# A change to a kernel

A Trainium2 kernel in Tile for eight cores. Each change is traced through the code before it is run; then its result is given, and at the end why.

## The inputs

From the reference program:

~~~python
kernel_name = 'mk_audio_tower_d1_tok_audfeat512_r4_da5b27'
~~~

The reference program's inputs, by name, type and shape, before any split over the cores:

~~~text
x: bfloat16 [32, 750, 128]
L0_tok_W: bfloat16 [2048, 128]
L0_tok_b: bfloat16 [128]
L0_tok_gamma: bfloat16 [128]
L0_tok_beta: bfloat16 [128]
L0_attn_gamma: bfloat16 [128]
L0_attn_w_qkv: bfloat16 [128, 1536]
L0_attn_b_qkv: bfloat16 [1536]
L0_attn_w_a: bfloat16 [128, 512]
L0_attn_b_a: bfloat16 [512]
L0_attn_w_out: bfloat16 [512, 128]
L0_attn_b_out: bfloat16 [128]
L0_ffn_router_w: bfloat16 [16, 128]
L0_ffn_router_b: bfloat16 [16]
L0_ffn_w1: bfloat16 [16, 512, 128]
L0_ffn_b1: bfloat16 [16, 512]
L0_ffn_w2: bfloat16 [16, 128, 512]
L0_ffn_b2: bfloat16 [16, 128]
~~~

## The kernel

This version passes the check below.

~~~python
from concourse import mybir
import concourse.bass as bass
BF = mybir.dt.bfloat16
F32 = mybir.dt.float32
U32 = mybir.dt.uint32
ACT = mybir.ActivationFunctionType
OP = mybir.AluOpType
AX = mybir.AxisListType
B, N, D, H, E, FF = 4, 92, 128, 8, 16, 512
T = B * N
TT = [(0, 128), (128, 128), (256, 112)]
EPS = 1e-5
def input_shard_spec():
    return {"x": (("core_a", "core_b", "hbm"), None, None)}
def kernel(tc, ins, outs):
    nc = tc.nc
    out = outs[0]
    pe, dve, act, pool, sp = nc.tensor, nc.vector, nc.scalar, nc.gpsimd, nc.sync
    with tc.sbuf_pool(name="sb", bufs=1) as sb, tc.psum_pool(name="ps", bufs=1) as ps:
        x = ins["x"][:].flatten_outer_dims()
        x_row = [0, 750, 1500, 2248]
        x_off = [0, 0, 0, 2]
        xT = [sb.tile([128, 1, 752], BF, name=f"xT{b}") for b in range(B)]
        w_tok = [sb.tile([128, 4, D], BF, name=f"wtok{i}") for i in range(4)]
        w_src = ins["L0_tok_W"][:].rearrange("(t d) e -> d t e", d=128)
        vec = sb.tile([82, 128], BF, name="vec")
        wa = sb.tile([128, 512], BF, name="wa")
        wqkv = sb.tile([128, 1536], BF, name="wqkv")
        wout = sb.tile([128, 4, 128], BF, name="wout")
        rwT = sb.tile([128, 1, 16], BF, name="rwT")
        w1T = sb.tile([128, 1, E * FF], BF, name="w1T")
        w2T = sb.tile([128, 4, E * D], BF, name="w2T")
        gam = sb.tile([128, 128], BF, name="gam")
        bet = sb.tile([128, 128], BF, name="bet")
        bout = sb.tile([128, 128], BF, name="bout")
        rb = sb.tile([128, E], BF, name="rb")
        bv = sb.tile([1, 512], BF, name="bv")
        b2 = sb.tile([E, 128], BF, name="b2")
        for i in range(4):
            sp.dma_start_transpose(out=xT[i][:], in_=x[x_row[i]:x_row[i] + 752, :])
            act.dma_start(out=w_tok[i][:], in_=w_src[:, 4 * i:4 * i + 4, :])
        bqkv = ins["L0_attn_b_qkv"]
        act.dma_start(out=vec[0:1, :], in_=ins["L0_tok_b"][:].rearrange("(r p) -> r p", p=128))
        act.dma_start(out=vec[1:2, :], in_=ins["L0_attn_gamma"][:].rearrange("(r p) -> r p", p=128))
        act.dma_start(out=vec[2:10, :], in_=bqkv[0:1024].rearrange("(r p) -> r p", p=128))
        act.dma_start(out=vec[10:14, :], in_=ins["L0_attn_b_a"][:].rearrange("(r p) -> r p", p=128))
        act.dma_start(out=vec[14:78, :], in_=ins["L0_ffn_b1"][:].rearrange("e (c p) -> (e c) p", p=128))
        def bcast(name):
            return ins[name][:].rearrange("(o e) -> o e", o=1).broadcast_to([128, ins[name].shape[0]])
        pool.dma_start(out=gam[:], in_=bcast("L0_tok_gamma"))
        pool.dma_start(out=bet[:], in_=bcast("L0_tok_beta"))
        sp.dma_start(out=wa[:], in_=ins["L0_attn_w_a"][:])
        sp.dma_start(out=wqkv[:], in_=ins["L0_attn_w_qkv"][:])
        pool.dma_start(out=bv[:], in_=bqkv[1024:1536].rearrange("(o e) -> o e", o=1))
        pool.dma_start(out=bout[:], in_=bcast("L0_attn_b_out"))
        pool.dma_start(out=rb[:], in_=bcast("L0_ffn_router_b"))
        pool.dma_start(out=b2[:], in_=ins["L0_ffn_b2"][:])
        sp.dma_start(out=wout[:], in_=ins["L0_attn_w_out"][:].rearrange("(c p) e -> p c e", p=128))
        sp.dma_start_transpose(out=rwT[:], in_=ins["L0_ffn_router_w"][:])
        sp.dma_start_transpose(out=w1T[:], in_=ins["L0_ffn_w1"][:].flatten_outer_dims())
        sp.dma_start_transpose(out=w2T[:], in_=ins["L0_ffn_w2"][:].flatten_outer_dims())
        ident = sb.tile([128, 128], BF, name="ident")
        ones = sb.tile([1, 128], BF, name="ones")
        mask = sb.tile([N, N], F32, name="mask")
        iota = sb.tile([128, E], F32, name="iota")
        half = sb.tile([128, N], F32, name="half")
        pool.memset(ident[:], 0.0)
        pool.affine_select(out=ident[:], in_=ident[:], compare_op=OP.not_equal, fill=1.0, base=0,
                           pattern=[[-1, 128]], channel_multiplier=1)
        pool.memset(mask[:], 0.125)
        pool.affine_select(out=mask[:], in_=mask[:], compare_op=OP.is_ge, fill=0.0, base=0,
                           pattern=[[1, N]], channel_multiplier=-1)
        pool.iota(iota[:], pattern=[[1, E]], base=0, channel_multiplier=0, allow_small_or_imprecise_dtypes=True)
        pool.memset(ones[:], 1.0)
        pool.memset(half[:], 0.5)
        mhalf = sb.tile([128, 3], F32, name="mhalf")
        pool.memset(mhalf[:], -0.5)
        cols = sb.tile([128, 82], F32, name="cols")
        v_ps = ps.tile([128, 128], BF, tag="tr", bufs=2, name="v_ps")
        pe.transpose(v_ps[:, 0:78], vec[0:78, :], ident[0:78, 0:78])
        dve.tensor_copy(cols[:, 0:78], v_ps[:, 0:78])
        ba_half = sb.tile([128, 4], F32, name="ba_half")
        dve.tensor_scalar(ba_half[:], cols[:, 10:14], 0.5, None, op0=OP.mult)
        def big(name):
            return ps.tile([128, 512], F32, tag="big", bufs=4, name=name)
        hT = sb.tile([128, T], BF, name="hT")
        for b in range(B):
            p = big("tok")
            for t in range(16):
                o = x_off[b] + t
                rhs = xT[b][:, 0, o:o + 8 * (N - 1) + 1:8]
                pe.matmul(p[:, 0:N], lhsT=w_tok[t // 4][:, t % 4, :], rhs=rhs, start=(t == 0), stop=(t == 15))
            act.activation(hT[:, b * N:(b + 1) * N], p[:, 0:N], ACT.Gelu, bias=cols[:, 0:1])
        mv1 = sb.tile([128, 3, 2], F32, name="mv1")
        mv2 = sb.tile([128, 3, 2], F32, name="mv2")
        sc = sb.tile([128, 3, 4], F32, name="sc")
        h = sb.tile([128, 3, 128], F32, name="h")
        hn = sb.tile([128, 3, 128], F32, name="hn")
        hb = sb.tile([128, 3, 128], F32, name="hb")
        xn = sb.tile([128, 3, 128], BF, name="xn")
        xnT = sb.tile([128, T], BF, name="xnT")
        def stats(mv, src, i, m):
            st = sb.tile([128, 6], F32, tag="st", bufs=3, name="st")
            dve.bn_stats(st[0:m, :], src)
            dve.bn_aggr(mv[0:m, i, :], st[0:m, :])
        def rsqrt(dst, src, k, op, m):
            pool.tensor_scalar(dst, src, k, None, op0=op)
            pool.tensor_tensor(dst, dst, mhalf[0:m, 0:1], op=OP.pow)
        for i, (o, m) in enumerate(TT):
            tp = ps.tile([128, 128], BF, tag="tr", bufs=2, name="tp")
            pe.transpose(tp[0:m, :], hT[:, o:o + m], ident[:])
            stats(mv1, tp[0:m, :], i, m)
            rsqrt(sc[0:m, i, 0:1], mv1[0:m, i, 1:2], EPS, OP.add, m)
            dve.tensor_scalar(hn[0:m, i, :], tp[0:m, :], mv1[0:m, i, 0:1], sc[0:m, i, 0:1],
                              op0=OP.subtract, op1=OP.mult)
            dve.tensor_tensor(hn[0:m, i, :], hn[0:m, i, :], gam[0:m, :], op=OP.mult)
            dve.tensor_tensor(h[0:m, i, :], hn[0:m, i, :], bet[0:m, :], op=OP.add)
            pool.tensor_tensor(hb[0:m, i, :], h[0:m, i, :], bout[0:m, :], op=OP.add)
            stats(mv2, h[0:m, i, :], i, m)
            s = sc[0:m, i, :]
            rsqrt(s[:, 0:1], mv2[0:m, i, 1:2], EPS, OP.add, m)
            dve.scalar_tensor_tensor(s[:, 1:2], mv2[0:m, i, 1:2], s[:, 0:1], s[:, 0:1], op0=OP.mult, op1=OP.mult)
            rsqrt(s[:, 2:3], s[:, 1:2], 1e-24 / 128.0, OP.max, m)
            dve.tensor_tensor(s[:, 3:4], s[:, 2:3], s[:, 0:1], op=OP.mult)
            dve.tensor_scalar(xn[0:m, i, :], h[0:m, i, :], mv2[0:m, i, 0:1], s[:, 3:4],
                              op0=OP.subtract, op1=OP.mult)
            tq = ps.tile([128, 128], BF, tag="tr", bufs=2, name="tq")
            pe.transpose(tq[:, 0:m], xn[0:m, i, :], ident[0:m, 0:m])
            act.activation(xnT[:, o:o + m], tq[:, 0:m], ACT.Copy, scale=cols[:, 1:2])
        v = sb.tile([N, B, 512], BF, name="v")
        for b in range(B):
            p = big("v")
            pe.matmul(p[0:N, :], lhsT=xnT[:, b * N:(b + 1) * N], rhs=wqkv[:, 1024:1536], start=True, stop=False)
            pe.matmul(p[0:N, :], lhsT=ones[:, 0:N], rhs=bv[:], start=False, stop=True)
            act.activation(v[:, b, :], p[0:N, :], ACT.Copy)
        oT = sb.tile([128, 4, T], BF, name="oT")
        for c in range(4):
            cs = slice(c * 128, (c + 1) * 128)
            pa = big("pa")
            pe.matmul(pa[:, 0:T], lhsT=wa[:, cs], rhs=xnT[:], start=True, stop=True)
            u = sb.tile([128, T], F32, tag="u", bufs=2, name="u")
            act.activation(u[:], pa[:, 0:T], ACT.Tanh, bias=ba_half[:, c:c + 1], scale=0.5)
            dve.tensor_scalar(u[:], u[:], 1.0, 2e-10, op0=OP.add, op1=OP.max)
            A = sb.tile([128, T], F32, tag="A", bufs=2, name="A")
            for b in range(B):
                bs = slice(b * N, (b + 1) * N)
                dve.tensor_tensor_scan(A[:, bs], u[:, bs], half[:], 1.0, op0=OP.mult, op1=OP.mult)
            Ac = sb.tile([128, T], F32, tag="Ac", bufs=2, name="Ac")
            dve.tensor_scalar(Ac[:], A[:], 1e-8, None, op0=OP.max)
            dve.reciprocal(Ac[:], Ac[:])
            pq = big("pq")
            pe.matmul(pq[:, 0:T], lhsT=wqkv[:, c * 128:(c + 1) * 128], rhs=xnT[:], start=True, stop=True)
            qs = sb.tile([128, T], BF, tag="qs", bufs=2, name="qs")
            dve.scalar_tensor_tensor(qs[:], pq[:, 0:T], cols[:, 2 + c:3 + c], A[:], op0=OP.add, op1=OP.mult)
            pk = big("pk")
            pe.matmul(pk[:, 0:T], lhsT=wqkv[:, 512 + c * 128:512 + (c + 1) * 128], rhs=xnT[:], start=True, stop=True)
            ks = sb.tile([128, T], BF, tag="ks", bufs=2, name="ks")
            dve.scalar_tensor_tensor(ks[:], pk[:, 0:T], cols[:, 6 + c:7 + c], Ac[:], op0=OP.add, op1=OP.mult)
            at = []
            for hh in range(2):
                r = slice(hh * 64, (hh + 1) * 64)
                sp_ = big("sim")
                for b in range(B):
                    bs = slice(b * N, (b + 1) * N)
                    pe.matmul(sp_[0:N, bs], lhsT=ks[r, bs], rhs=qs[r, bs], start=True, stop=True)
                a_ = sb.tile([N, B, N], BF, tag="attn", bufs=4, name="attn")
                dve.tensor_tensor(a_[:], sp_[0:N, 0:T].rearrange("p (b n) -> p b n", b=B),
                                  mask[:].rearrange("p (o n) -> p o n", o=1).broadcast_to([N, B, N]), op=OP.mult)
                at.append(a_)
            po = ps.tile([128, 512], F32, tag="y", bufs=2, name="po")
            for hh in range(2):
                hd = 2 * c + hh
                for b in range(B):
                    pe.matmul(po[hh * 64:(hh + 1) * 64, b * N:(b + 1) * N], lhsT=v[:, b, hd * 64:(hd + 1) * 64],
                              rhs=at[hh][:, b, :], start=True, stop=True)
            act.activation(oT[:, c, :], po[:, 0:T], ACT.Copy)
        h2 = sb.tile([128, 3, 128], F32, name="h2")
        acc = sb.tile([128, 3, 128], F32, name="acc")
        xt = sb.tile([128, 3, 128], BF, name="xt")
        xtT = sb.tile([128, T], BF, name="xtT")
        mv3 = sb.tile([128, 3, 2], F32, name="mv3")
        rs3 = sb.tile([128, 3, 1], F32, name="rs3")
        g = sb.tile([128, 3, E], F32, name="g")
        for i, (o, m) in enumerate(TT):
            p = ps.tile([128, 512], F32, tag="y", bufs=2, name="proj")
            for c in range(4):
                pe.matmul(p[0:m, 0:128], lhsT=oT[:, c, o:o + m], rhs=wout[:, c, :], start=(c == 0), stop=(c == 3))
            dve.tensor_tensor(h2[0:m, i, :], p[0:m, 0:128], hb[0:m, i, :], op=OP.add)
            stats(mv3, h2[0:m, i, :], i, m)
            rsqrt(rs3[0:m, i, :], mv3[0:m, i, 1:2], EPS, OP.add, m)
            dve.tensor_scalar(xt[0:m, i, :], h2[0:m, i, :], mv3[0:m, i, 0:1], rs3[0:m, i, :],
                              op0=OP.subtract, op1=OP.mult)
            tq = ps.tile([128, 128], BF, tag="tr", bufs=2, name="tq2")
            pe.transpose(tq[:, 0:m], xt[0:m, i, :], ident[0:m, 0:m])
            act.activation(xtT[:, o:o + m], tq[:, 0:m], ACT.Copy)
        gb = sb.tile([128, 3, E], BF, name="gb")
        gT = sb.tile([E, 3, 128], BF, name="gT")
        for i, (o, m) in enumerate(TT):
            lp = ps.tile([128, 512], F32, tag="y", bufs=2, name="lp")
            pe.matmul(lp[0:m, 0:E], lhsT=xtT[:, o:o + m], rhs=rwT[:, 0, :], start=True, stop=True)
            lg = sb.tile([128, E], F32, tag="lg", bufs=2, name="lg")
            dve.tensor_tensor(lg[0:m, :], lp[0:m, 0:E], rb[0:m, :], op=OP.add)
            m8 = sb.tile([128, 8], F32, tag="m8", bufs=2, name="m8")
            i8 = sb.tile([128, 8], U32, tag="i8", bufs=2, name="i8")
            f8 = sb.tile([128, 8], F32, tag="f8", bufs=2, name="f8")
            dve.max(m8[0:m, :], lg[0:m, :])
            dve.max_index(i8[0:m, :], m8[0:m, :], lg[0:m, :])
            dve.tensor_copy(f8[0:m, :], i8[0:m, :])
            nm = sb.tile([128, 1], F32, tag="nm", bufs=2, name="nm")
            dve.tensor_scalar(nm[0:m, :], m8[0:m, 0:1], -0.5, None, op0=OP.mult)
            pr = sb.tile([128, E], F32, tag="pr", bufs=2, name="pr")
            ssum = sb.tile([128, 1], F32, tag="ssum", bufs=2, name="ssum")
            th = sb.tile([128, E], F32, tag="th", bufs=2, name="th")
            act.activation(th[0:m, :], lg[0:m, :], ACT.Tanh, bias=nm[0:m, :], scale=0.5)
            dve.tensor_scalar(pr[0:m, :], th[0:m, :], -1.0, 1.0, op0=OP.mult, op1=OP.add)
            dve.reciprocal(pr[0:m, :], pr[0:m, :])
            dve.scalar_tensor_tensor(pr[0:m, :], th[0:m, :], 1.0, pr[0:m, :], op0=OP.add, op1=OP.mult)
            dve.tensor_reduce(ssum[0:m, :], pr[0:m, :], axis=AX.X, op=OP.add)
            dve.reciprocal(ssum[0:m, :], ssum[0:m, :])
            e1 = sb.tile([128, E], F32, tag="e1", bufs=2, name="e1")
            dve.tensor_scalar(e1[0:m, :], iota[0:m, :], f8[0:m, 0:1], None, op0=OP.is_equal)
            dve.scalar_tensor_tensor(e1[0:m, :], iota[0:m, :], f8[0:m, 1:2], e1[0:m, :], op0=OP.is_equal, op1=OP.add)
            dve.scalar_tensor_tensor(g[0:m, i, :], e1[0:m, :], ssum[0:m, :], pr[0:m, :], op0=OP.mult, op1=OP.mult)
            dve.tensor_copy(gb[0:m, i, :], g[0:m, i, :])
            tg = ps.tile([128, 128], BF, tag="tr", bufs=2, name="tg")
            pe.transpose(tg[0:E, 0:m], gb[0:m, i, :], ident[0:m, 0:m])
            dve.tensor_copy(gT[:, i, 0:m], tg[0:E, 0:m])
            bp = ps.tile([128, 512], F32, tag="y", bufs=2, name="bp")
            pe.matmul(bp[0:m, 0:128], lhsT=gT[:, i, 0:m], rhs=b2[:], start=True, stop=True)
            dve.tensor_tensor(acc[0:m, i, :], bp[0:m, 0:128], h2[0:m, i, :], op=OP.add)
        NB = 3
        hbuf = [sb.tile([128, 4, 384], BF, name=f"hbuf{k}") for k in range(NB)]
        for k in range(NB):
            pool.memset(hbuf[k][:, :, T:384], 0.0)
        mine = sb.tile([128, 3, 128], BF, name="mine")
        pool.memset(mine[96:128, 2, :], 0.0)
        for e in range(E):
            hx = hbuf[e % NB]
            for c in range(4):
                p = big("ph")
                pe.matmul(p[:, 0:T], lhsT=w1T[:, 0, e * FF + c * 128:e * FF + (c + 1) * 128], rhs=xtT[:],
                          start=True, stop=True)
                act.activation(hx[:, c, 0:T], p[:, 0:T], ACT.Gelu, bias=cols[:, 14 + 4 * e + c:15 + 4 * e + c])
            y = ps.tile([128, 512], F32, tag="y", bufs=2, name="y")
            for i, (o, m) in enumerate(TT):
                for c in range(4):
                    pe.matmul(y[:, i * 128:(i + 1) * 128], lhsT=hx[:, c, o:o + 128],
                              rhs=w2T[:, c, e * D:(e + 1) * D], start=(c == 0), stop=(c == 3))
                dst = acc if e < E - 1 else mine
                dve.scalar_tensor_tensor(dst[0:m, i, :], y[0:m, i * 128:(i + 1) * 128], g[0:m, i, e:e + 1],
                                         acc[0:m, i, :], op0=OP.mult, op1=OP.add)
        every = sb.tile([128, 8, 3, 128], BF, name="every")
        with tc.collective(replica_groups=[list(range(8))], shared_outs=[every[:]], sems=1) as cc:
            (recv,) = cc.sems
            cc.remote_dma_broadcast_einops(every[:].rearrange("p r i d -> p r (i d)"),
                                           mine[:].rearrange("p i d -> p (i d)"), remote_sem=recv,
                                           repeat="R p f -> S p R f")
            cc.wait_inc(recv, 16, acquire=[every[:]])
        of = out[:].rearrange("(r b) n d -> r (b n) d", r=8)
        sp.dma_start(out=of[:, 0:128, :].rearrange("r p d -> p r d"), in_=every[:, :, 0, :])
        act.dma_start(out=of[:, 128:256, :].rearrange("r p d -> p r d"), in_=every[:, :, 1, :])
        sp.dma_start(out=of[:, 256:T, :].rearrange("r p d -> p r d"), in_=every[0:112, :, 2, :])
~~~

## The check

Each version is built for the chip and then run in the instruction-level simulator with its race detector on. The run must end, and the outputs must be finite and agree with the reference within bounds. A version can fail by a data race, a semaphore race, a deadlock, NaN or inf, wrong values, a read of memory that it has not written, or a refusal by the build. The simulator fills memory that was never written with NaN and refuses most reads of bytes that still belong to an earlier tile. Tile gives a tile its slot at its first write; tiles of one tag take their slots in the order in which the code first writes them, while other ready work may be reordered; a deadlock over slots is found when the kernel is built.

## Change 1, to the kernel above

~~~diff
--- before.py
+++ after.py
@@ -1,3 +1,4 @@
+import contextlib
 from concourse import mybir
 import concourse.bass as bass
 BF = mybir.dt.bfloat16
@@ -6,94 +7,133 @@
 ACT = mybir.ActivationFunctionType
 OP = mybir.AluOpType
 AX = mybir.AxisListType
+ENG = mybir.EngineType
 B, N, D, H, E, FF = 4, 92, 128, 8, 16, 512
 T = B * N
+HT = T // 2
 TT = [(0, 128), (128, 128), (256, 112)]
 EPS = 1e-5
+LOG_1E10 = 23.025850929840455
+WG = 4
+GC = E * FF // WG
 def input_shard_spec():
     return {"x": (("core_a", "core_b", "hbm"), None, None)}
 def kernel(tc, ins, outs):
     nc = tc.nc
     out = outs[0]
     pe, dve, act, pool, sp = nc.tensor, nc.vector, nc.scalar, nc.gpsimd, nc.sync
-    with tc.sbuf_pool(name="sb", bufs=1) as sb, tc.psum_pool(name="ps", bufs=1) as ps:
+    with contextlib.ExitStack() as ctx:
+        sb = ctx.enter_context(tc.sbuf_pool(name="sb", bufs=1))
+        ps = ctx.enter_context(tc.psum_pool(name="ps", bufs=1))
+        ctx.enter_context(tc.manual_schedule(engines={ENG.Activation, ENG.Pool, ENG.SP, ENG.PE, ENG.DVE}))
+        def big(name, dt=F32):
+            return ps.tile([128, 512 if dt == F32 else 1024], dt, tag="big", bufs=6, name=name)
         x = ins["x"][:].flatten_outer_dims()
         x_row = [0, 750, 1500, 2248]
         x_off = [0, 0, 0, 2]
         xT = [sb.tile([128, 1, 752], BF, name=f"xT{b}") for b in range(B)]
-        w_tok = [sb.tile([128, 4, D], BF, name=f"wtok{i}") for i in range(4)]
+        w_tok = [sb.tile([128, 8, D], BF, name=f"wtok{i}") for i in range(2)]
         w_src = ins["L0_tok_W"][:].rearrange("(t d) e -> d t e", d=128)
-        vec = sb.tile([82, 128], BF, name="vec")
         wa = sb.tile([128, 512], BF, name="wa")
         wqkv = sb.tile([128, 1536], BF, name="wqkv")
         wout = sb.tile([128, 4, 128], BF, name="wout")
         rwT = sb.tile([128, 1, 16], BF, name="rwT")
-        w1T = sb.tile([128, 1, E * FF], BF, name="w1T")
-        w2T = sb.tile([128, 4, E * D], BF, name="w2T")
-        gam = sb.tile([128, 128], BF, name="gam")
-        bet = sb.tile([128, 128], BF, name="bet")
-        bout = sb.tile([128, 128], BF, name="bout")
-        rb = sb.tile([128, E], BF, name="rb")
-        bv = sb.tile([1, 512], BF, name="bv")
+        w1T = [sb.tile([128, 1, GC], BF, name=f"w1T{k}") for k in range(WG)]
+        w1b = [sb.tile([127, GC], BF, name=f"w1b{k}") for k in range(WG)]
+        w1p = [sb.tile([128, FF], BF, name=f"w1p{e}") for e in range(E)]
+        w2T = [sb.tile([128, 4, E * D // WG], BF, name=f"w2T{k}") for k in range(WG)]
         b2 = sb.tile([E, 128], BF, name="b2")
+        rows = {}
+        def row(eng, name):
+            n = ins[name].shape[0]
+            rows[name] = sb.tile([1, n], BF, name="row_" + name)
+            eng.dma_start(out=rows[name][:], in_=ins[name][:].rearrange("(o e) -> o e", o=1))
         for i in range(4):
             sp.dma_start_transpose(out=xT[i][:], in_=x[x_row[i]:x_row[i] + 752, :])
-            act.dma_start(out=w_tok[i][:], in_=w_src[:, 4 * i:4 * i + 4, :])
-        bqkv = ins["L0_attn_b_qkv"]
-        act.dma_start(out=vec[0:1, :], in_=ins["L0_tok_b"][:].rearrange("(r p) -> r p", p=128))
-        act.dma_start(out=vec[1:2, :], in_=ins["L0_attn_gamma"][:].rearrange("(r p) -> r p", p=128))
-        act.dma_start(out=vec[2:10, :], in_=bqkv[0:1024].rearrange("(r p) -> r p", p=128))
-        act.dma_start(out=vec[10:14, :], in_=ins["L0_attn_b_a"][:].rearrange("(r p) -> r p", p=128))
-        act.dma_start(out=vec[14:78, :], in_=ins["L0_ffn_b1"][:].rearrange("e (c p) -> (e c) p", p=128))
-        def bcast(name):
-            return ins[name][:].rearrange("(o e) -> o e", o=1).broadcast_to([128, ins[name].shape[0]])
-        pool.dma_start(out=gam[:], in_=bcast("L0_tok_gamma"))
-        pool.dma_start(out=bet[:], in_=bcast("L0_tok_beta"))
-        sp.dma_start(out=wa[:], in_=ins["L0_attn_w_a"][:])
-        sp.dma_start(out=wqkv[:], in_=ins["L0_attn_w_qkv"][:])
-        pool.dma_start(out=bv[:], in_=bqkv[1024:1536].rearrange("(o e) -> o e", o=1))
-        pool.dma_start(out=bout[:], in_=bcast("L0_attn_b_out"))
-        pool.dma_start(out=rb[:], in_=bcast("L0_ffn_router_b"))
-        pool.dma_start(out=b2[:], in_=ins["L0_ffn_b2"][:])
-        sp.dma_start(out=wout[:], in_=ins["L0_attn_w_out"][:].rearrange("(c p) e -> p c e", p=128))
-        sp.dma_start_transpose(out=rwT[:], in_=ins["L0_ffn_router_w"][:])
-        sp.dma_start_transpose(out=w1T[:], in_=ins["L0_ffn_w1"][:].flatten_outer_dims())
-        sp.dma_start_transpose(out=w2T[:], in_=ins["L0_ffn_w2"][:].flatten_outer_dims())
+        act.dma_start(out=w_tok[0][:], in_=w_src[:, 0:8, :])
+        act.dma_start(out=w_tok[1][:], in_=w_src[:, 8:16, :])
+        row(pool, "L0_tok_b")
+        row(pool, "L0_tok_gamma")
+        row(pool, "L0_tok_beta")
+        row(pool, "L0_attn_gamma")
+        row(pool, "L0_attn_b_a")
+        row(pool, "L0_attn_b_qkv")
         ident = sb.tile([128, 128], BF, name="ident")
-        ones = sb.tile([1, 128], BF, name="ones")
+        ones = sb.tile([1, 512], BF, name="ones")
         mask = sb.tile([N, N], F32, name="mask")
         iota = sb.tile([128, E], F32, name="iota")
-        half = sb.tile([128, N], F32, name="half")
-        pool.memset(ident[:], 0.0)
+        cmax = sb.tile([128, N], F32, name="cmax")
+        mhalf = sb.tile([128, 3], F32, name="mhalf")
+        mv1 = sb.tile([128, 3, 2], F32, name="mv1")
+        mv2 = sb.tile([128, 3, 2], F32, name="mv2")
+        mv3 = sb.tile([128, 3, 2], F32, name="mv3")
+        dve.memset(ones[:], 1.0)
+        dve.memset(ident[:], 0.0)
+        dve.memset(mhalf[:], -0.5)
+        dve.memset(cmax[:], 80.0)
+        dve.memset(mask[:], 0.125)
+        for mv in (mv1, mv2, mv3):
+            dve.memset(mv[:], 1.0)
         pool.affine_select(out=ident[:], in_=ident[:], compare_op=OP.not_equal, fill=1.0, base=0,
                            pattern=[[-1, 128]], channel_multiplier=1)
-        pool.memset(mask[:], 0.125)
         pool.affine_select(out=mask[:], in_=mask[:], compare_op=OP.is_ge, fill=0.0, base=0,
                            pattern=[[1, N]], channel_multiplier=-1)
         pool.iota(iota[:], pattern=[[1, E]], base=0, channel_multiplier=0, allow_small_or_imprecise_dtypes=True)
-        pool.memset(ones[:], 1.0)
-        pool.memset(half[:], 0.5)
-        mhalf = sb.tile([128, 3], F32, name="mhalf")
-        pool.memset(mhalf[:], -0.5)
-        cols = sb.tile([128, 82], F32, name="cols")
-        v_ps = ps.tile([128, 128], BF, tag="tr", bufs=2, name="v_ps")
-        pe.transpose(v_ps[:, 0:78], vec[0:78, :], ident[0:78, 0:78])
-        dve.tensor_copy(cols[:, 0:78], v_ps[:, 0:78])
-        ba_half = sb.tile([128, 4], F32, name="ba_half")
-        dve.tensor_scalar(ba_half[:], cols[:, 10:14], 0.5, None, op0=OP.mult)
-        def big(name):
-            return ps.tile([128, 512], F32, tag="big", bufs=4, name=name)
+        row(pool, "L0_attn_b_out")
+        row(pool, "L0_ffn_router_b")
+        pool.dma_start(out=b2[:], in_=ins["L0_ffn_b2"][:])
+        sp.dma_start(out=wa[:], in_=ins["L0_attn_w_a"][:])
+        sp.dma_start(out=wqkv[:], in_=ins["L0_attn_w_qkv"][:])
+        w1_src = ins["L0_ffn_w1"][:].flatten_outer_dims()
+        w2_src = ins["L0_ffn_w2"][:].flatten_outer_dims()
+        def load_w1(k):
+            sp.dma_start_transpose(out=w1T[k][:], in_=w1_src[k * GC:(k + 1) * GC, :])
+        def load_bc(k):
+            sp.dma_start(out=w1b[k][:], in_=w1T[k][127:128, 0:1, :].broadcast_to([1, 127, GC]))
+        def load_w2(k):
+            n = E * D // WG
+            sp.dma_start_transpose(out=w2T[k][:], in_=w2_src[k * n:(k + 1) * n, :])
+        b1_src = ins["L0_ffn_b1"][:]
+        load_w1(0)
+        load_w1(1)
+        load_bc(0)
+        sp.dma_start(out=wout[:], in_=ins["L0_attn_w_out"][:].rearrange("(c p) e -> p c e", p=128))
+        sp.dma_start_transpose(out=rwT[:], in_=ins["L0_ffn_router_w"][:])
+        load_w1(2)
+        load_bc(1)
+        load_w2(0)
+        load_w1(3)
+        load_bc(2)
+        load_w2(1)
+        load_bc(3)
+        load_w2(2)
+        load_w2(3)
         hT = sb.tile([128, T], BF, name="hT")
+        gbr = sb.tile([128, 400], F32, name="gbr")
+        gam, bet, bout, rb = gbr[:, 0:128], gbr[:, 128:256], gbr[:, 256:384], gbr[:, 384:400]
+        gac = sb.tile([128, 1], F32, name="gac")
         for b in range(B):
             p = big("tok")
             for t in range(16):
                 o = x_off[b] + t
                 rhs = xT[b][:, 0, o:o + 8 * (N - 1) + 1:8]
-                pe.matmul(p[:, 0:N], lhsT=w_tok[t // 4][:, t % 4, :], rhs=rhs, start=(t == 0), stop=(t == 15))
-            act.activation(hT[:, b * N:(b + 1) * N], p[:, 0:N], ACT.Gelu, bias=cols[:, 0:1])
-        mv1 = sb.tile([128, 3, 2], F32, name="mv1")
-        mv2 = sb.tile([128, 3, 2], F32, name="mv2")
-        sc = sb.tile([128, 3, 4], F32, name="sc")
+                pe.matmul(p[:, 0:N], lhsT=w_tok[t // 8][:, t % 8, :], rhs=rhs, start=(t == 0), stop=False)
+            pe.matmul(p[:, 0:N], lhsT=rows["L0_tok_b"][:], rhs=ones[:, 0:N], start=False, stop=True)
+            act.activation(hT[:, b * N:(b + 1) * N], p[:, 0:N], ACT.Gelu)
+            if b == 0:
+                p = big("gbr")
+                o = 0
+                for name in ("L0_tok_gamma", "L0_tok_beta", "L0_attn_b_out", "L0_ffn_router_b"):
+                    n = ins[name].shape[0]
+                    pe.matmul(p[:, o:o + n], lhsT=ones[:, 0:128], rhs=rows[name][:], start=True, stop=True)
+                    o += n
+                pe.matmul(p[:, 400:401], lhsT=rows["L0_attn_gamma"][:], rhs=ones[:, 0:1], start=True, stop=True)
+                dve.tensor_copy(gbr[:], p[:, 0:400])
+                dve.tensor_copy(gac[:], p[:, 400:401])
+        act.preload_act_table_set("natural_log_exp_and_others")
+        r1 = sb.tile([128, 3], F32, name="r1")
+        r2 = sb.tile([128, 3], F32, name="r2")
+        r3 = sb.tile([128, 3], F32, name="r3")
         h = sb.tile([128, 3, 128], F32, name="h")
         hn = sb.tile([128, 3, 128], F32, name="hn")
         hb = sb.tile([128, 3, 128], F32, name="hb")
@@ -103,160 +143,252 @@
             st = sb.tile([128, 6], F32, tag="st", bufs=3, name="st")
             dve.bn_stats(st[0:m, :], src)
             dve.bn_aggr(mv[0:m, i, :], st[0:m, :])
-        def rsqrt(dst, src, k, op, m):
-            pool.tensor_scalar(dst, src, k, None, op0=op)
-            pool.tensor_tensor(dst, dst, mhalf[0:m, 0:1], op=OP.pow)
-        for i, (o, m) in enumerate(TT):
-            tp = ps.tile([128, 128], BF, tag="tr", bufs=2, name="tp")
-            pe.transpose(tp[0:m, :], hT[:, o:o + m], ident[:])
-            stats(mv1, tp[0:m, :], i, m)
-            rsqrt(sc[0:m, i, 0:1], mv1[0:m, i, 1:2], EPS, OP.add, m)
-            dve.tensor_scalar(hn[0:m, i, :], tp[0:m, :], mv1[0:m, i, 0:1], sc[0:m, i, 0:1],
+        def rsqrt(dst, src):
+            pool.tensor_scalar(dst, src, EPS, None, op0=OP.add)
+            pool.tensor_tensor(dst, dst, mhalf[:, 0:1], op=OP.pow)
+        def ln1(i):
+            o, m = TT[i]
+            tp = big("tp", BF)
+            pe.transpose(tp[0:m, 0:128], hT[:, o:o + m], ident[:])
+            stats(mv1, tp[0:m, 0:128], i, m)
+            rsqrt(r1[:, i:i + 1], mv1[:, i, 1:2])
+            dve.scalar_tensor_tensor(hn[0:m, i, :], tp[0:m, 0:128], mv1[0:m, i, 0:1], gam[0:m, :],
+                                     op0=OP.subtract, op1=OP.mult)
+        def ln1b(i):
+            o, m = TT[i]
+            dve.scalar_tensor_tensor(h[0:m, i, :], hn[0:m, i, :], r1[0:m, i:i + 1], bet[0:m, :],
+                                     op0=OP.mult, op1=OP.add)
+            stats(mv2, h[0:m, i, :], i, m)
+            dve.tensor_scalar(r2[:, i:i + 1], mv2[:, i, 1:2], 1e-24 / 128.0 * EPS, None, op0=OP.max)
+            act.activation(r2[:, i:i + 1], r2[:, i:i + 1], ACT.Ln)
+            act.activation(r2[:, i:i + 1], r2[:, i:i + 1], ACT.Exp, scale=-0.5)
+            pool.tensor_tensor(hb[0:m, i, :], h[0:m, i, :], bout[0:m, :], op=OP.add)
+        def ln2(i):
+            o, m = TT[i]
+            dve.tensor_scalar(xn[0:m, i, :], h[0:m, i, :], mv2[0:m, i, 0:1], r2[0:m, i:i + 1],
                               op0=OP.subtract, op1=OP.mult)
-            dve.tensor_tensor(hn[0:m, i, :], hn[0:m, i, :], gam[0:m, :], op=OP.mult)
-            dve.tensor_tensor(h[0:m, i, :], hn[0:m, i, :], bet[0:m, :], op=OP.add)
-            pool.tensor_tensor(hb[0:m, i, :], h[0:m, i, :], bout[0:m, :], op=OP.add)
-            stats(mv2, h[0:m, i, :], i, m)
-            s = sc[0:m, i, :]
-            rsqrt(s[:, 0:1], mv2[0:m, i, 1:2], EPS, OP.add, m)
-            dve.scalar_tensor_tensor(s[:, 1:2], mv2[0:m, i, 1:2], s[:, 0:1], s[:, 0:1], op0=OP.mult, op1=OP.mult)
-            rsqrt(s[:, 2:3], s[:, 1:2], 1e-24 / 128.0, OP.max, m)
-            dve.tensor_tensor(s[:, 3:4], s[:, 2:3], s[:, 0:1], op=OP.mult)
-            dve.tensor_scalar(xn[0:m, i, :], h[0:m, i, :], mv2[0:m, i, 0:1], s[:, 3:4],
-                              op0=OP.subtract, op1=OP.mult)
-            tq = ps.tile([128, 128], BF, tag="tr", bufs=2, name="tq")
+            tq = big("tq", BF)
             pe.transpose(tq[:, 0:m], xn[0:m, i, :], ident[0:m, 0:m])
-            act.activation(xnT[:, o:o + m], tq[:, 0:m], ACT.Copy, scale=cols[:, 1:2])
+            act.activation(xnT[:, o:o + m], tq[:, 0:m], ACT.Copy, scale=gac[:])
+        ln1(0)
+        ln1(1)
+        ln1b(0)
+        ln1(2)
+        ln1b(1)
+        ln2(0)
+        ln1b(2)
+        ln2(1)
+        ln2(2)
         v = sb.tile([N, B, 512], BF, name="v")
-        for b in range(B):
-            p = big("v")
-            pe.matmul(p[0:N, :], lhsT=xnT[:, b * N:(b + 1) * N], rhs=wqkv[:, 1024:1536], start=True, stop=False)
-            pe.matmul(p[0:N, :], lhsT=ones[:, 0:N], rhs=bv[:], start=False, stop=True)
-            act.activation(v[:, b, :], p[0:N, :], ACT.Copy)
         oT = sb.tile([128, 4, T], BF, name="oT")
-        for c in range(4):
-            cs = slice(c * 128, (c + 1) * 128)
-            pa = big("pa")
-            pe.matmul(pa[:, 0:T], lhsT=wa[:, cs], rhs=xnT[:], start=True, stop=True)
-            u = sb.tile([128, T], F32, tag="u", bufs=2, name="u")
-            act.activation(u[:], pa[:, 0:T], ACT.Tanh, bias=ba_half[:, c:c + 1], scale=0.5)
-            dve.tensor_scalar(u[:], u[:], 1.0, 2e-10, op0=OP.add, op1=OP.max)
-            A = sb.tile([128, T], F32, tag="A", bufs=2, name="A")
-            for b in range(B):
+        U = [dict() for _ in range(4)]
+        def linear(name, w, brow, base, u):
+            bh, cp = divmod(u, 2)
+            p = big(name)
+            for j in range(2):
+                c = base + (2 * cp + j) * 128
+                pe.matmul(p[:, j * HT:(j + 1) * HT], lhsT=brow[:, c:c + 128], rhs=ones[:, 0:HT], start=True, stop=False)
+                pe.matmul(p[:, j * HT:(j + 1) * HT], lhsT=w[:, c:c + 128], rhs=xnT[:, bh * HT:(bh + 1) * HT],
+                          start=False, stop=True)
+            return p
+        def s1(u):
+            pa = linear("pa", wa, rows["L0_attn_b_a"], 0, u)
+            L = sb.tile([128, T], F32, tag="L", bufs=3, name="L")
+            dve.tensor_scalar(L[:], pa[:, 0:T], -LOG_1E10, None, op0=OP.max)
+            act.activation(L[:], L[:], ACT.Exp, scale=-1.0)
+            act.activation(L[:], L[:], ACT.Ln, bias=1.0)
+            U[u]["L"] = L
+        def s2(u):
+            L = U[u]["L"]
+            C = sb.tile([128, T], F32, tag="C", bufs=2, name="C")
+            for b in range(4):
                 bs = slice(b * N, (b + 1) * N)
-                dve.tensor_tensor_scan(A[:, bs], u[:, bs], half[:], 1.0, op0=OP.mult, op1=OP.mult)
-            Ac = sb.tile([128, T], F32, tag="Ac", bufs=2, name="Ac")
-            dve.tensor_scalar(Ac[:], A[:], 1e-8, None, op0=OP.max)
-            dve.reciprocal(Ac[:], Ac[:])
-            pq = big("pq")
-            pe.matmul(pq[:, 0:T], lhsT=wqkv[:, c * 128:(c + 1) * 128], rhs=xnT[:], start=True, stop=True)
+                dve.tensor_tensor_scan(C[:, bs], L[:, bs], cmax[:], 0.0, op0=OP.add, op1=OP.min)
+            A = sb.tile([128, T], F32, tag="A", bufs=4, name="A")
+            P = sb.tile([128, T], F32, tag="P", bufs=4, name="P")
+            act.activation(A[:], C[:], ACT.Exp, scale=-1.0)
+            act.activation(P[:], C[:], ACT.Exp)
+            U[u]["A"], U[u]["P"] = A, P
+        def s3(u):
+            pq = linear("pq", wqkv, rows["L0_attn_b_qkv"], 0, u)
             qs = sb.tile([128, T], BF, tag="qs", bufs=2, name="qs")
-            dve.scalar_tensor_tensor(qs[:], pq[:, 0:T], cols[:, 2 + c:3 + c], A[:], op0=OP.add, op1=OP.mult)
-            pk = big("pk")
-            pe.matmul(pk[:, 0:T], lhsT=wqkv[:, 512 + c * 128:512 + (c + 1) * 128], rhs=xnT[:], start=True, stop=True)
+            dve.tensor_tensor(qs[:], pq[:, 0:T], U[u]["A"][:], op=OP.mult)
+            pk = linear("pk", wqkv, rows["L0_attn_b_qkv"], 512, u)
             ks = sb.tile([128, T], BF, tag="ks", bufs=2, name="ks")
-            dve.scalar_tensor_tensor(ks[:], pk[:, 0:T], cols[:, 6 + c:7 + c], Ac[:], op0=OP.add, op1=OP.mult)
-            at = []
+            dve.scalar_tensor_tensor(ks[:], U[u]["P"][:], 1e8, pk[:, 0:T], op0=OP.min, op1=OP.mult)
+            U[u]["qs"], U[u]["ks"] = qs, ks
+        def s4(u, j):
+            qs, ks = U[u]["qs"], U[u]["ks"]
+            sim = big("sim")
             for hh in range(2):
                 r = slice(hh * 64, (hh + 1) * 64)
-                sp_ = big("sim")
-                for b in range(B):
-                    bs = slice(b * N, (b + 1) * N)
-                    pe.matmul(sp_[0:N, bs], lhsT=ks[r, bs], rhs=qs[r, bs], start=True, stop=True)
-                a_ = sb.tile([N, B, N], BF, tag="attn", bufs=4, name="attn")
-                dve.tensor_tensor(a_[:], sp_[0:N, 0:T].rearrange("p (b n) -> p b n", b=B),
-                                  mask[:].rearrange("p (o n) -> p o n", o=1).broadcast_to([N, B, N]), op=OP.mult)
-                at.append(a_)
-            po = ps.tile([128, 512], F32, tag="y", bufs=2, name="po")
-            for hh in range(2):
-                hd = 2 * c + hh
-                for b in range(B):
-                    pe.matmul(po[hh * 64:(hh + 1) * 64, b * N:(b + 1) * N], lhsT=v[:, b, hd * 64:(hd + 1) * 64],
-                              rhs=at[hh][:, b, :], start=True, stop=True)
-            act.activation(oT[:, c, :], po[:, 0:T], ACT.Copy)
+                for b in range(2):
+                    bs = slice(j * HT + b * N, j * HT + (b + 1) * N)
+                    o = (hh * 2 + b) * N
+                    pe.matmul(sim[0:N, o:o + N], lhsT=ks[r, bs], rhs=qs[r, bs], start=True, stop=True)
+            a_ = sb.tile([N, 4, N], BF, tag="attn", bufs=4, name="attn")
+            dve.tensor_tensor(a_[:], sim[0:N, 0:T].rearrange("p (b n) -> p b n", b=4),
+                              mask[:].rearrange("p (o n) -> p o n", o=1).broadcast_to([N, 4, N]), op=OP.mult)
+            U[u][f"at{j}"] = a_
+        def s5(u):
+            bh, cp = divmod(u, 2)
+            po = big("po")
+            for j in range(2):
+                for hh in range(2):
+                    hd = 2 * (2 * cp + j) + hh
+                    for b in range(2):
+                        o = j * HT + b * N
+                        pe.matmul(po[hh * 64:(hh + 1) * 64, o:o + N],
+                                  lhsT=v[:, 2 * bh + b, hd * 64:(hd + 1) * 64],
+                                  rhs=U[u][f"at{j}"][:, 2 * hh + b, :], start=True, stop=True)
+            act.activation(oT[:, 2 * cp:2 * cp + 2, bh * HT:(bh + 1) * HT],
+                           po[:, 0:T].rearrange("p (c t) -> p c t", c=2), ACT.Copy)
+        def val(b):
+            p = big("v")
+            pe.matmul(p[0:N, :], lhsT=ones[:, 0:N], rhs=rows["L0_attn_b_qkv"][:, 1024:1536], start=True, stop=False)
+            pe.matmul(p[0:N, :], lhsT=xnT[:, b * N:(b + 1) * N], rhs=wqkv[:, 1024:1536], start=False, stop=True)
+            act.activation(v[:, b, :], p[0:N, :], ACT.Copy)
+        def sub(eng, e):
+            k, o = e // 4, e % 4 * FF
+            eng.tensor_tensor(w1p[e][0:127, :], w1T[k][0:127, 0, o:o + FF], w1b[k][:, o:o + FF], op=OP.subtract)
+        for e in range(E):
+            sp.dma_start(out=w1p[e][127:128, :], in_=b1_src[e:e + 1, :])
         h2 = sb.tile([128, 3, 128], F32, name="h2")
-        acc = sb.tile([128, 3, 128], F32, name="acc")
         xt = sb.tile([128, 3, 128], BF, name="xt")
-        xtT = sb.tile([128, T], BF, name="xtT")
-        mv3 = sb.tile([128, 3, 2], F32, name="mv3")
-        rs3 = sb.tile([128, 3, 1], F32, name="rs3")
+        xtT = [sb.tile([128, 128], BF, name=f"xtT{i}") for i in range(3)]
+        acc = [sb.tile([128, 128], F32, name=f"acc{i}") for i in range(3)]
+        xtE = [sb.tile([128, 128], BF, name=f"xtE{i}") for i in range(3)]
+        mine = [sb.tile([128, 128], BF, name=f"mine{i}") for i in range(3)]
         g = sb.tile([128, 3, E], F32, name="g")
-        for i, (o, m) in enumerate(TT):
-            p = ps.tile([128, 512], F32, tag="y", bufs=2, name="proj")
+        R = [dict() for _ in range(3)]
+        for i in range(3):
+            dve.memset(xtE[i][:], 1.0)
+        dve.memset(mine[2][96:128, :], 0.0)
+        def proj(i):
+            o, m = TT[i]
+            p = big("proj")
             for c in range(4):
                 pe.matmul(p[0:m, 0:128], lhsT=oT[:, c, o:o + m], rhs=wout[:, c, :], start=(c == 0), stop=(c == 3))
             dve.tensor_tensor(h2[0:m, i, :], p[0:m, 0:128], hb[0:m, i, :], op=OP.add)
             stats(mv3, h2[0:m, i, :], i, m)
-            rsqrt(rs3[0:m, i, :], mv3[0:m, i, 1:2], EPS, OP.add, m)
-            dve.tensor_scalar(xt[0:m, i, :], h2[0:m, i, :], mv3[0:m, i, 0:1], rs3[0:m, i, :],
+            rsqrt(r3[:, i:i + 1], mv3[:, i, 1:2])
+            dve.tensor_scalar(xt[0:m, i, :], h2[0:m, i, :], mv3[0:m, i, 0:1], r3[0:m, i:i + 1],
                               op0=OP.subtract, op1=OP.mult)
-            tq = ps.tile([128, 128], BF, tag="tr", bufs=2, name="tq2")
+        def xtr(i):
+            o, m = TT[i]
+            tq = big("tq2", BF)
             pe.transpose(tq[:, 0:m], xt[0:m, i, :], ident[0:m, 0:m])
-            act.activation(xtT[:, o:o + m], tq[:, 0:m], ACT.Copy)
-        gb = sb.tile([128, 3, E], BF, name="gb")
-        gT = sb.tile([E, 3, 128], BF, name="gT")
-        for i, (o, m) in enumerate(TT):
-            lp = ps.tile([128, 512], F32, tag="y", bufs=2, name="lp")
-            pe.matmul(lp[0:m, 0:E], lhsT=xtT[:, o:o + m], rhs=rwT[:, 0, :], start=True, stop=True)
+            dve.tensor_copy(xtE[i][0:127, 0:m], tq[0:127, 0:m])
+            act.activation(xtT[i][:, 0:m], tq[:, 0:m], ACT.Copy)
+            lp = big("lp")
+            pe.matmul(lp[0:m, 0:E], lhsT=xtT[i][:, 0:m], rhs=rwT[:, 0, :], start=True, stop=True)
             lg = sb.tile([128, E], F32, tag="lg", bufs=2, name="lg")
+            m8 = sb.tile([128, 8], F32, tag="m8", bufs=2, name="m8")
+            nm = sb.tile([128, 1], F32, tag="nm", bufs=2, name="nm")
+            th = sb.tile([128, E], F32, tag="th", bufs=2, name="th")
             dve.tensor_tensor(lg[0:m, :], lp[0:m, 0:E], rb[0:m, :], op=OP.add)
-            m8 = sb.tile([128, 8], F32, tag="m8", bufs=2, name="m8")
+            dve.max(m8[0:m, :], lg[0:m, :])
+            dve.tensor_scalar(nm[0:m, :], m8[0:m, 0:1], -0.5, None, op0=OP.mult)
+            R[i].update(lg=lg, m8=m8, nm=nm, th=th)
+        def gates(i):
+            o, m = TT[i]
+            lg, m8, nm, th = (R[i][k] for k in ("lg", "m8", "nm", "th"))
+            act.activation(th[0:m, :], lg[0:m, :], ACT.Tanh, bias=nm[0:m, :], scale=0.5)
             i8 = sb.tile([128, 8], U32, tag="i8", bufs=2, name="i8")
             f8 = sb.tile([128, 8], F32, tag="f8", bufs=2, name="f8")
-            dve.max(m8[0:m, :], lg[0:m, :])
+            ssum = sb.tile([128, 1], F32, tag="ssum", bufs=2, name="ssum")
+            e1 = sb.tile([128, E], F32, tag="e1", bufs=2, name="e1")
+            pr = sb.tile([128, E], F32, tag="pr", bufs=2, name="pr")
+            gb = sb.tile([128, E], BF, tag="gb", bufs=2, name="gb")
+            gT = sb.tile([E, 128], BF, tag="gT", bufs=2, name="gT")
             dve.max_index(i8[0:m, :], m8[0:m, :], lg[0:m, :])
             dve.tensor_copy(f8[0:m, :], i8[0:m, :])
-            nm = sb.tile([128, 1], F32, tag="nm", bufs=2, name="nm")
-            dve.tensor_scalar(nm[0:m, :], m8[0:m, 0:1], -0.5, None, op0=OP.mult)
-            pr = sb.tile([128, E], F32, tag="pr", bufs=2, name="pr")
-            ssum = sb.tile([128, 1], F32, tag="ssum", bufs=2, name="ssum")
-            th = sb.tile([128, E], F32, tag="th", bufs=2, name="th")
-            act.activation(th[0:m, :], lg[0:m, :], ACT.Tanh, bias=nm[0:m, :], scale=0.5)
+            dve.tensor_scalar(e1[0:m, :], iota[0:m, :], f8[0:m, 0:1], None, op0=OP.is_equal)
+            dve.scalar_tensor_tensor(e1[0:m, :], iota[0:m, :], f8[0:m, 1:2], e1[0:m, :], op0=OP.is_equal, op1=OP.add)
             dve.tensor_scalar(pr[0:m, :], th[0:m, :], -1.0, 1.0, op0=OP.mult, op1=OP.add)
             dve.reciprocal(pr[0:m, :], pr[0:m, :])
             dve.scalar_tensor_tensor(pr[0:m, :], th[0:m, :], 1.0, pr[0:m, :], op0=OP.add, op1=OP.mult)
             dve.tensor_reduce(ssum[0:m, :], pr[0:m, :], axis=AX.X, op=OP.add)
             dve.reciprocal(ssum[0:m, :], ssum[0:m, :])
-            e1 = sb.tile([128, E], F32, tag="e1", bufs=2, name="e1")
-            dve.tensor_scalar(e1[0:m, :], iota[0:m, :], f8[0:m, 0:1], None, op0=OP.is_equal)
-            dve.scalar_tensor_tensor(e1[0:m, :], iota[0:m, :], f8[0:m, 1:2], e1[0:m, :], op0=OP.is_equal, op1=OP.add)
             dve.scalar_tensor_tensor(g[0:m, i, :], e1[0:m, :], ssum[0:m, :], pr[0:m, :], op0=OP.mult, op1=OP.mult)
-            dve.tensor_copy(gb[0:m, i, :], g[0:m, i, :])
-            tg = ps.tile([128, 128], BF, tag="tr", bufs=2, name="tg")
-            pe.transpose(tg[0:E, 0:m], gb[0:m, i, :], ident[0:m, 0:m])
-            dve.tensor_copy(gT[:, i, 0:m], tg[0:E, 0:m])
-            bp = ps.tile([128, 512], F32, tag="y", bufs=2, name="bp")
-            pe.matmul(bp[0:m, 0:128], lhsT=gT[:, i, 0:m], rhs=b2[:], start=True, stop=True)
-            dve.tensor_tensor(acc[0:m, i, :], bp[0:m, 0:128], h2[0:m, i, :], op=OP.add)
-        NB = 3
-        hbuf = [sb.tile([128, 4, 384], BF, name=f"hbuf{k}") for k in range(NB)]
-        for k in range(NB):
-            pool.memset(hbuf[k][:, :, T:384], 0.0)
-        mine = sb.tile([128, 3, 128], BF, name="mine")
-        pool.memset(mine[96:128, 2, :], 0.0)
-        for e in range(E):
-            hx = hbuf[e % NB]
+            dve.tensor_copy(gb[0:m, :], g[0:m, i, :])
+            R[i].update(gb=gb, gT=gT)
+        def gates2(i):
+            o, m = TT[i]
+            gb, gT = R[i]["gb"], R[i]["gT"]
+            tg = big("tg", BF)
+            pe.transpose(tg[0:E, 0:m], gb[0:m, :], ident[0:m, 0:m])
+            dve.tensor_copy(gT[:, 0:m], tg[0:E, 0:m])
+            bp = big("bp")
+            pe.matmul(bp[0:m, 0:128], lhsT=gT[:, 0:m], rhs=b2[:], start=True, stop=True)
+            dve.tensor_tensor(acc[i][0:m, :], bp[0:m, 0:128], h2[0:m, i, :], op=OP.add)
+        HB = [None] * 64
+        def up(i, e):
+            o, m = TT[i]
+            ph = big("ph")
             for c in range(4):
-                p = big("ph")
-                pe.matmul(p[:, 0:T], lhsT=w1T[:, 0, e * FF + c * 128:e * FF + (c + 1) * 128], rhs=xtT[:],
+                pe.matmul(ph[:, c * 128:c * 128 + m], lhsT=w1p[e][:, c * 128:(c + 1) * 128], rhs=xtE[i][:, 0:m],
                           start=True, stop=True)
-                act.activation(hx[:, c, 0:T], p[:, 0:T], ACT.Gelu, bias=cols[:, 14 + 4 * e + c:15 + 4 * e + c])
+            hx = sb.tile([128, 4, 128], BF, tag="hx", bufs=4, name="hx")
+            if i == 2:
+                pool.memset(hx[:, :, m:128], 0.0)
+            act.activation(hx[:, :, 0:m], ph[:].rearrange("p (c t) -> p c t", c=4)[:, :, 0:m], ACT.Gelu)
+            R[i][e] = hx
+        def down(i, e):
+            o, m = TT[i]
+            hx = R[i][e]
             y = ps.tile([128, 512], F32, tag="y", bufs=2, name="y")
-            for i, (o, m) in enumerate(TT):
-                for c in range(4):
-                    pe.matmul(y[:, i * 128:(i + 1) * 128], lhsT=hx[:, c, o:o + 128],
-                              rhs=w2T[:, c, e * D:(e + 1) * D], start=(c == 0), stop=(c == 3))
-                dst = acc if e < E - 1 else mine
-                dve.scalar_tensor_tensor(dst[0:m, i, :], y[0:m, i * 128:(i + 1) * 128], g[0:m, i, e:e + 1],
-                                         acc[0:m, i, :], op0=OP.mult, op1=OP.add)
-        every = sb.tile([128, 8, 3, 128], BF, name="every")
-        with tc.collective(replica_groups=[list(range(8))], shared_outs=[every[:]], sems=1) as cc:
-            (recv,) = cc.sems
-            cc.remote_dma_broadcast_einops(every[:].rearrange("p r i d -> p r (i d)"),
-                                           mine[:].rearrange("p i d -> p (i d)"), remote_sem=recv,
-                                           repeat="R p f -> S p R f")
-            cc.wait_inc(recv, 16, acquire=[every[:]])
+            for c in range(4):
+                pe.matmul(y[:, 0:128], lhsT=hx[:, c, :], rhs=w2T[e // 4][:, c, e % 4 * D:(e % 4 + 1) * D],
+                          start=(c == 0), stop=(c == 3))
+            dst = acc[i] if e < E - 1 else mine[i]
+            dve.scalar_tensor_tensor(dst[0:m, :], y[0:m, 0:128], g[0:m, i, e:e + 1], acc[i][0:m, :],
+                                     op0=OP.mult, op1=OP.add)
+        s1(0); s1(1)
+        val(0); val(1)
+        s2(0); s1(2); s2(1); s3(0); s1(3)
+        s4(0, 0); s4(0, 1)
+        s3(1); s2(2); s5(0)
+        s4(1, 0); s4(1, 1)
+        s2(3); s5(1)
+        for e in range(8):
+            sub(pool, e)
+        proj(0)
+        val(2); val(3)
+        s3(2)
+        xtr(0)
+        act.preload_act_table_set("gelu_and_others")
+        gates(0)
+        s4(2, 0)
+        up(0, 0)
+        gates2(0)
+        up(0, 1)
+        s4(2, 1)
+        for e in range(8, E):
+            sub(pool, e)
+        work = [
+            lambda: s3(3), lambda: s5(2), lambda: s4(3, 0), lambda: s4(3, 1), lambda: s5(3),
+            lambda: proj(1), lambda: None, lambda: None, lambda: proj(2), lambda: xtr(1), lambda: gates(1),
+            lambda: gates2(1),
+        ]
+        work2 = [lambda: xtr(2), lambda: gates(2), lambda: gates2(2)]
+        every = [sb.tile([128, 8, 128], BF, name=f"every{i}") for i in range(3)]
         of = out[:].rearrange("(r b) n d -> r (b n) d", r=8)
-        sp.dma_start(out=of[:, 0:128, :].rearrange("r p d -> p r d"), in_=every[:, :, 0, :])
-        act.dma_start(out=of[:, 128:256, :].rearrange("r p d -> p r d"), in_=every[:, :, 1, :])
-        sp.dma_start(out=of[:, 256:T, :].rearrange("r p d -> p r d"), in_=every[0:112, :, 2, :])
+        def exchange(i):
+            o, m = TT[i]
+            with tc.collective(replica_groups=[list(range(8))], shared_outs=[every[i][:]], sems=1) as cc:
+                cc.remote_dma_broadcast_einops(every[i][:], mine[i][:], remote_sem=cc.sems[0],
+                                               repeat="R p f -> S p R f")
+                cc.wait_inc(cc.sems[0], 16, acquire=[every[i][:]])
+            sp.dma_start(out=of[:, o:o + m, :].rearrange("r p d -> p r d"), in_=every[i][0:m])
+        units = [(i, e) for i in range(3) for e in range(E)]
+        for n, (i, e) in enumerate(units):
+            if n + 2 < len(units):
+                up(*units[n + 2])
+            down(i, e)
+            if i == 0 and work:
+                work.pop(0)()
+            if i == 1 and work2:
+                work2.pop(0)()
+            if e == E - 1:
+                exchange(i)
~~~

### Trace

1. The hunks in order.
 - All five engines go under `manual_schedule`. PSUM becomes tag `big` with 6 slots plus `y` with 2; tag `tr` goes.
 - Weights are split into `w_tok[2]`, `w1T[4]`, `w1b[4]`, `w1p[16]`, `w2T[4]`. Bias columns become rows on partition 0, added by K=1 matmuls.
 - LN1 and LN2 are regrouped: `r1`, `r2` (through Ln/Exp), `gbr`, `gac`.
 - Attention is recut into units u = (bh, cp) with tags L 3, C 2, A 4, P 4, qs/ks 2, attn 4. `sim` now holds both heads.
 - The FFN runs per token tile: `xtE`, `w1p`, `hx` 4, `acc[i]`, `mine[i]`. Three exchanges replace one.

2. PSUM size. An F32 `big` is 512·4 = 2048 B and a BF one is 1024·2 = 2048 B, one bank each. 6 + 2 = 8 banks, exactly the memory.

3. Can an in-order schedule lock over slots? Each reader is printed before the write that reuses its slot.
 - L: `s1(3)` is the fourth tile and needs `s2(0)`, which precedes it in the call list.
 - qs: `s3(2)` needs `s4(0,1)`, which is earlier. attn: `s4(2,0)` is the fifth and needs `s5(0)`; `s4(3,0)` is the seventh and needs `s5(1)`.
 - hx: `up` runs two units ahead with 4 slots.
 - No cycle appears among the printed lines.

4. Work list. Twelve items pop at n = 0..11. `xtr(1)` pops at n=9, and `up(1,0)` is issued at n=14. `gates2(1)` pops at n=11, before `down(1,0)` at n=16. `work2` pops at n=16..18, and `up(2,0)` comes at n=30. `proj(1)` (n=5) reads oT columns 128:256, which need `s5(2)` (n=1) and `s5(3)` (n=4). Last trip: n=47, `down(2,15)`, then `exchange(2)`. Every producer comes first.

5. Numbers in LN and the gates. `r2` is max(var, 7.8e-32) to the power -0.5; the old product s2·s0 also reduces to 1/sqrt(var). Partitions 112..127 of `mv*` for i=2 are read by `mv1[:, i, 1:2]`; `dve.memset(mv[:], 1.0)` wrote them. In `s1`, ln(1+exp(-x)) with x ≥ -23.03 is at most about 23.03. The scan caps at 80, so `P` ≤ 5.5e34 stays finite and `op0=OP.min` at 1e8 follows. NaN and inf do not arise here.

6. The FFN bias trick. `xt` is centred over 128 features, so x127 = -Σ others. `w1p` rows 0..126 hold w_d - w_127, and row 127 holds b1. `dve.memset(xtE[i][:], 1.0)` supplies the one in partition 127, because the copy covers only `[0:127, 0:m]`. The bf16 rounding of the sum is of ordinary size. Expert e is in group e//4, and 4·512 = GC = 2048.

7. Unwritten bytes? For i=2 `hx[:, :, 112:128]` is filled by the pool memset, and `down` reads all 128 columns. `mine[2][96:128]` is zeroed and 0:112 is written at e=15. The Gelu read of `ph` stops at m. `every[i][0:m]` is read after `wait_inc(..., 16, acquire=...)`. These close.

8. `load_bc`: a `[1, 127, 2048]` view with a step of zero goes into `[127, 2048]`. Element counts agree, and the source partition dimension stays dim 0. Whether the builder accepts unequal ranks is not printed, so nothing rests on it.

9. Accumulation bits. In `linear` each j finishes its group before the next `start=True`, and the clear leaves data alone. `gbr` holds five single-matmul groups in disjoint columns. Neither loses a partial sum.

10. K=1 and K=128 matmuls follow each other in one bank in `linear`. The K=128 operand covers every row of the array, including those of the K=1 tile, so these are not disjoint row tiles.

11. `s4`: are its eight-byte-aligned column slices enough to separate the writes? The old code called `sp_ = big("sim")` inside `for hh`, giving one bank per head. The new code calls `sim = big("sim")` before `for hh in range(2)`. Operands are `ks[r, bs]` and `qs[r, bs]` with r = 0:64 for hh=0 and 64:128 for hh=1. First call, u=0, j=0:
 - hh=0 writes `sim[0:92, 0:92]` and `[0:92, 92:184]` from row tile 0.
 - hh=1 writes `[0:92, 184:276]` and `[0:92, 276:368]` from row tile 64.
 - 368 fp32 are 1472 B, so all four lie in one bank and in quadrants 0 to 2.

12. What orders the second matmul against the third? They use disjoint row groups, so the array can run them concurrently; the Trainium skill's TensorE page states that matmuls on different row groups start about 4 ns apart. Finishing in program order does not prevent overlap. The PSUM page says different row tiles may not access one bank at the same time, that software must synchronise them, and that such writes into one bank × quadrant raise a collision. At 92 columns this is well above the four-column threshold. Tile gives two TensorE instructions queue order only, and no instruction stands between `hh=0, b=1` and `hh=1, b=0`. The conflict stays open, in all eight calls of `s4`.

13. `s5` for comparison: hh selects output partitions 0:64 or 64:128, with K=92 on the same rows. Those are column tiles on disjoint partitions, which may share a bank.

14. Exchanges: each has its own tile, its own semaphore and a wait for 16. `exchange(0)` follows `down(0,15)`, which read `w2T[3]`, the last local transpose in the list.

15. Weighing: the dataflow, slots and arithmetic hold; the rank question of step 8 is unseen. The first fault to be met should be at `s4(0,0)`, where two row tiles write one PSUM bank with nothing ordering them. The forecast is a PSUM bank conflict, with some doubt over whether the checker models concurrency between row tiles.

Verdict before the run: it fails with a data race (chance of passing: 36 in 100).

### Result

The version failed with a data race.

~~~text
concourse.bass_interp.WorkerRaceCondition: Worker process crashed during simulation: 1 (exit code 1), 2 (exit code 1), 3 (exit code 1), 4 (exit code 1), 5 (exit code 1), 6 (exit code 1), 7 (exit code 1), 8 (exit code 1)
Worker 1 raised bass_rust.PsumBankConflict: PSUM bank conflict (core 0): PE WRITE(sim_471) and the earlier PE WRITE(sim_471) both use PSUM bank 1, partitions 0-31, and nothing orders them: the earlier instruction is PE instruction #218 and engine PE is only synchronized with PE instructions through #206. PSUM collision: two Tensor Engine matmuls from different row tiles (stationary operands at SBUF partitions 0 and 64, tiling mode 64x128) write the same PSUM bank quadrant (partitions 0-91 and 0-91) without ordering. The PE array runs different row tiles of one tiling mode concurrently; on trn2 [cut]
Prior Instruction I-473 :  PE Matmult out=[dt.float32@sim_471_set+92:[[512, 92], [1, 92]]] in=[dt.bfloat16@qs_453_set+92:[[368, 64], [1, 92]], dt.bfloat16@ks_460_set+92:[[368, 64], [1, 92]]] start_tensor_calc=True stop_tensor_calc=True tile_size=(64, 128) tile_position=(0, 0) ldweights=False  layer=timed_kernel
Current Instruction I-474 :  PE Matmult out=[dt.float32@sim_471_set+184:[[512, 92], [1, 92]]] in=[dt.bfloat16@qs_453_set+23552:[[368, 64], [1, 92]], dt.bfloat16@ks_460_set+23552:[[368, 64], [1, 92]]] start_tensor_calc=True stop_tensor_calc=True tile_size=(64, 128) tile_position=(64, 0) ldweights=False  layer=timed_kernel
Prior Instruction Traceback:
File "kernel.py", line 350, in kernel
s4(0, 0); s4(0, 1)
File "kernel.py", line 228, in s4
pe.matmul(sim[0:N, o:o + N], lhsT=ks[r, bs], rhs=qs[r, bs], start=True, stop=True)
~~~

## Trying a fix

Steps 11 and 12 found this. The message names `sim_471`: prior I-473 at `tile_position=(0, 0)`, current I-474 at (64, 0), writing columns from 92 and 184 of bank 1. A repair has to give each head its own bank; no other printed place mixes row tiles of one mode.

~~~diff
--- before.py
+++ after.py
@@ -220,14 +220,13 @@
         def s4(u, j):
             qs, ks = U[u]["qs"], U[u]["ks"]
-            sim = big("sim")
+            a_ = sb.tile([N, 4, N], BF, tag="attn", bufs=4, name="attn")
             for hh in range(2):
                 r = slice(hh * 64, (hh + 1) * 64)
+                sim = big("sim")
                 for b in range(2):
                     bs = slice(j * HT + b * N, j * HT + (b + 1) * N)
-                    o = (hh * 2 + b) * N
-                    pe.matmul(sim[0:N, o:o + N], lhsT=ks[r, bs], rhs=qs[r, bs], start=True, stop=True)
-            a_ = sb.tile([N, 4, N], BF, tag="attn", bufs=4, name="attn")
-            dve.tensor_tensor(a_[:], sim[0:N, 0:T].rearrange("p (b n) -> p b n", b=4),
-                              mask[:].rearrange("p (o n) -> p o n", o=1).broadcast_to([N, 4, N]), op=OP.mult)
+                    pe.matmul(sim[0:N, b * N:(b + 1) * N], lhsT=ks[r, bs], rhs=qs[r, bs], start=True, stop=True)
+                dve.tensor_tensor(a_[:, 2 * hh:2 * hh + 2, :], sim[0:N, 0:HT].rearrange("p (b n) -> p b n", b=2),
+                                  mask[:].rearrange("p (o n) -> p o n", o=1).broadcast_to([N, 2, N]), op=OP.mult)
             U[u][f"at{j}"] = a_
         def s5(u):
~~~

Each head now fills its own `big` tile, and both matmuls in it come from one row tile. A reused bank waits for the reads of its former tile, printed earlier, so six slots still suffice and PSUM stays at eight banks. `a_` keeps its layout for `s5`. The remaining risk is a fault behind the first: the feed-forward part and the three exchanges have not been shown to run. A pass is the likelier outcome. Chance of passing: 77 in 100.

The patched version passed the check.

The pass confirms that one bank per head closes the conflict, that six `big` slots still suffice, and that the feed-forward part and the three exchanges run clean; the patched version was not run on a chip. The patch cures the fault and adds no order between the heads' matmuls. The try said that a repair has to give each head its own bank; that is too strict, since one bank with an ordering between the two heads' matmuls would also meet the rule. It gives up the single mask multiply over both heads: each call of `s4` now takes two `big` tiles and two DVE instructions.

## Why change 1 failed

The rule is the PSUM page's: different row tiles may not access one PSUM bank at the same time, and software must separate them. Disjoint columns do not help. The earlier passing kernel was protected by calling `sp_ = big("sim")` inside the head loop, one bank per head.

A chip would be harmed: the page reports error 1004 for such writes into one bank and quadrant at four or more fp32 columns, and these have 92.

The trace in hindsight. The forecast was right, by the right cause; steps 11 and 12 decided it.

Recounted: 4·92 = 368 columns, 1472 B; 92 rows reach quadrants 0 to 2; 6 + 2 banks; eight calls of `s4`; `r2`'s floor 7.8e-32; e^80 about 5.5e34. All agree. Step 1 is too broad on one point, which step 6 puts right: the `L0_ffn_b1` columns do not become rows on partition 0 for K=1 matmuls, but go to row 127 of each `w1p[e]`.

Step 15's doubt whether the checker models row-tile concurrency is settled: it does. Step 8's unequal ranks rested on unseen builder behaviour; the patched version leaves `load_bc` alone and passes, so the builder accepts it. Step 3 left some tags (`st`, `m8`, `gb`) uncounted, and the pass shows no lock over them.

To carry over. When a change merges matmuls into one PSUM tile, check where each stationary operand starts in SBUF: writes from different row tiles of one tiling mode into one bank and quadrant need an ordering between them, even on disjoint columns.
